# A change to a kernel

A Trainium2 kernel in raw Bass. Each change is traced through the code before it is run; then its result is given, and at the end why.

## The inputs

The reference program's inputs, by name, type and shape:

~~~text
L0_attn_x: float32 [8, 512, 256]
L0_attn_w_qkv: float32 [256, 768]
L0_attn_w_out: float32 [256, 256]
L0_attn_decay_param: float32 [16]
L0_ffn_router_w: float32 [32, 256]
L0_ffn_router_b: float32 [32]
L0_ffn_gate_w: float32 [32, 192, 256]
L0_ffn_up_w: float32 [32, 192, 256]
L0_ffn_down_w: float32 [32, 256, 192]
L0_ffn_shared_gate_w: float32 [192, 256]
L0_ffn_shared_up_w: float32 [192, 256]
L0_ffn_shared_down_w: float32 [256, 192]
~~~

## The kernel

This version passes the check below. Parts that the changes do not touch are left out, as marked.

~~~python
import concourse.bass as bass
from concourse import mybir
from contextlib import ExitStack
def moe_block(nc, x, w_qkv, w_out, decay_param, router_w, router_b, gate_w, up_w, down_w,
              shared_gate_w, shared_up_w, shared_down_w, w_late, out):
    f32, f16, i32, u32 = mybir.dt.float32, mybir.dt.float16, mybir.dt.int32, mybir.dt.uint32
    ALU = mybir.AluOpType
    ACT = mybir.ActivationFunctionType
    AX = mybir.AxisListType
    P = 128
    NB, S, H = x.shape
    T = NB * S
    NT = T // P
    TS = S // P
    HC = H // P
    HEADS = decay_param.shape[0]
    D = H // HEADS
    E, I, _ = gate_w.shape
    K = 4
# ... lines 20 to 22 left out
    GU = 2 * I
    GUW = HC * 2 * GU
    DNW = 4 * H
    EW = GUW + DNW
    NE = E + 1
    PREP = 3
    EARLY = PREP * NB
    ROUTED = T * K // P + E - 1
    TILES = NT + ROUTED
    ROUND = 4
    DEEP = 16
    XG = 7
    BATCH = 8
    FEW = 4
# ... lines 37 to 43 stand in the diff
    with ctx:
        def sb(name, shape, dt):
            return ctx.enter_context(nc.sbuf_tensor(name, shape, dt))
        def ps(name, shape, dt=f32):
            return ctx.enter_context(nc.psum_tensor(name, shape, dt))
        def sem(name):
            return ctx.enter_context(nc.semaphore(name))
        ACCS = 3
        xrow = nc.dram_tensor("xrow_scratch", [T, ROW // 2], f32, kind="Internal").ap()
        xlist = nc.dram_tensor("xlist_scratch", [E * CAP, ROW // 2], f32, kind="Internal").ap()
        acc = [nc.dram_tensor(f"acc{n}_scratch", [T + P, H], f32, kind="Internal").ap() for n in range(ACCS)]
        xrow_tiles = xrow.rearrange("(j p) w -> j p w", p=P)
# ... lines 56 to 61 stand in the diff
        out_v = out.rearrange("b (p j) h -> b p j h", j=TS)
        W = sb("W", [P, NE * EW], f16)
        LATE = (NE - EARLY) * EW // 2
        late = W[:, EARLY * EW:NE * EW].bitcast(f32)
        ARENA = 8448
        arena = sb("arena", [P, ARENA], f32)[:, :]
        def carver(region, size):
            at = [0]
            def carve(words):
                a = at[0]
                at[0] += words
                assert at[0] <= size, (at[0], size)
                return region[:, a:at[0]]
            return carve
        carve = carver(late, LATE)
        xnT = carve(HC * S).rearrange("p (c t) -> p c t", c=HC)
        wqkv_sb = carve(HC * 3 * H).rearrange("p (c n) -> p c n", c=HC)
        wout_sb = carve(HC * H).rearrange("p (c n) -> p c n", c=HC)
        kv = [carve(S) for _ in range(HC)]
        kphi = [carve(S) for _ in range(HC)]
        qks = [carve(S) for _ in range(HC)]
        qphi = [carve(S) for _ in range(HC)]
        ksum = [carve(S) for _ in range(HC)]
        kvsum = [carve(S) for _ in range(HC)]
# ... lines 86 to 88 left out
        xn = carve(TS * H).rearrange("p (j h) -> p j h", j=TS)
        head_sums = carve(P // D)
        minus16 = carve(P // 2).bitcast(f16)
# ... lines 92 to 94 left out
        carve = carver(arena, ARENA)
        gu_nat = carve(PREP * 3 * H).rearrange("p (e m h) -> p e m h", e=PREP, m=3)
        dn_nat = carve(PREP * HC * (I + IC)).rearrange("p (e c i) -> p e c i", e=PREP, c=HC)
        row_words = carve(TS * H).rearrange("p (j h) -> p j h", j=TS)
        rows = row_words.bitcast(f16)
        x_sb = [carve(TS * H).rearrange("p (j h) -> p j h", j=TS) for _ in range(2)]
        x1_sb = carve(TS * H).rearrange("p (j h) -> p j h", j=TS)
        xn2 = x1_sb
        xT2 = [carve(H).bitcast(f16).rearrange("p (s c t) -> p s c t", s=2, c=HC) for _ in range(2)]
        carve = carver(arena, ARENA)
        STAGES = 2
        PART_AT = [0, GU, 2 * GU, 2 * GU + 2 * H]
        PARTS = len(PART_AT) - 1
        stage = [[carve(PART_AT[p + 1] - PART_AT[p]) for p in range(PARTS)] for _ in range(STAGES)]
        owner_all = carve(LISTED)
        owner_i = carve(LISTED)[0:1].bitcast(i32)
        row_i = carve(LISTED)[0:1].bitcast(i32)
        counts, tiles, tile_end = carve(E), carve(E), carve(E)
        at_end, step_up = carve(E), carve(E)
        ended = [carve(E) for _ in range(2)]
        half_word = carve(I)
        matched, share, token = carve(DEEP * K), carve(DEEP), carve(DEEP).bitcast(i32)
        STAGED = PREP * (3 * H + HC * (I + IC))
# ... lines 118 to 125 stand in the diff
        aT = [carve(3 * P // 2).bitcast(f16).rearrange("p (n t) -> p n t", n=3) for _ in range(2)]
        sums = [[W[:, 2 * H * TS * (ACCS * b + n):2 * H * TS * (ACCS * b + n + 1)].bitcast(f32).rearrange("p (j h) -> p j h", j=TS)
                 for n in range(ACCS)] for b in range(NB)]
        ident32 = sb("ident32", [P, P], f32)
        ident16 = sb("ident16", [P, P], f16)
        decay_in = sb("decay_in", [HEADS, 1], f32)
        decay = sb("decay", [P, HC], f32)
        rb = sb("rb", [P, E], f32)
        rwT = sb("rwT", [P, HC, 2, E], f16)
        logits = sb("logits", [P, TS, E], f32)
        top8 = sb("top8", [P, TS, 8], f32)
        idx8 = sb("idx8", [P, TS, 8], u32)
        carrier = sb("carrier", [P, 1], f32)
        iota_i = top8[:, :, :].rearrange("p j k -> p (j k)").bitcast(i32)
        iota_e = sb("iota_e", [P, E], f32)
        row = sb("row", [P, 2], f32)
        before = sb("before", [P, P], f16)
        one16 = sb("one16", [P, 1], f16)
        ones16 = one16[:, :].to_broadcast([P, P])
        one = sb("one", [P, 1], f32)
        tiles_i = idx8[:, :, :].rearrange("p j k -> p (j k)").bitcast(i32)
        owner = sb("owner", [P, 2], f32)
        first = sb("first", [P, 2], f32)
        first_row = sb("first_row", [P, 2], f32)
        picks = sb("picks", [P, TS * K * E], f16)
        taken = sb("taken", [P, TS, E], f16)
        paired = logits[:, :, :].rearrange("p j e -> p (j e)").bitcast(f16).rearrange("p (j k e) -> p j k e", j=TS, k=2)
        seen = [sb(f"seen{n}", [P, TS, E], f16) for n in range(2)]
        rank = sb("rank", [P, TS * K], f32)
        dest = sb("dest", [P, K * NT], i32)
        LISTS = 4
        list_row = [sb(f"list_row{n}", [P, ROW // 2], f32) for n in range(LISTS)]
# ... lines 158 to 165 stand in the diff
        mv = [sb(f"mv{n}", [P, TS, 2], f32) for n in range(2)]
        vare = [sb(f"vare{n}", [P, TS], f32) for n in range(2)]
        rstd = [sb(f"rstd{n}", [P, TS], f32) for n in range(2)]
        headsel = x1_sb[0:HEADS, 1, :]
        ones_row = x1_sb[0:1, 2, 0:P]
        rw_nat = x1_sb[0:E, 0, :]
        rb_row = x1_sb[0:1, 3, 0:E]
        psT = [ps(f"psT{n}", [P, 512]) for n in range(3)]
        psK = ps("psK", [P, S])
# ... lines 175 to 181 stand in the diff
        psA = [bank[:, 0:3 * P // 2].bitcast(f16) for bank in (psV, psT[2])]
        psY = [psD[:, 0, 0:H], psD[:, 1, 0:H]]
        consts_loaded = sem("consts_loaded")
        wattn_loaded = sem("wattn_loaded")
        x_loaded = [sem(f"x_loaded{n}") for n in range(2)]
        residual_loaded = sem("residual_loaded")
        wstage_loaded = [sem(f"wstage_loaded{q}") for q in range(PREP)]
        minus_made = sem("minus_made")
        x1_stored = sem("x1_stored")
        xrow_stored = sem("xrow_stored")
# ... lines 192 to 228 left out
        ids_made, route_made = sem("ids_made"), sem("route_made")
        share_shifted, share_exp, share_done = sem("share_shifted"), sem("share_exp"), sem("share_done")
        exps_done, picks_made, taken_done, seen_done = sem("exps_done"), sem("picks_made"), sem("taken_done"), sem("seen_done")
        rank_ready, picks_ranked, rank_done, dest_done = sem("rank_ready"), sem("picks_ranked"), sem("rank_done"), sem("dest_done")
        pay_stored = sem("pay_stored")
        list_loaded = [sem(f"list_loaded{n}") for n in range(LISTS)]
        rows_listed = [sem(f"rows_listed{n}") for n in range(LISTS)]
        dump_stored, zeros_made, zeros_stored = sem("dump_stored"), sem("zeros_made"), sem("zeros_stored")
        chain = sem("chain")
        counts_ready, counts_kept, pads_made, pad_stored, pads_listed = sem("counts_ready"), sem("counts_kept"), sem("pads_made"), sem("pad_stored"), sem("pads_listed")
# ... lines 239 to 248 stand in the diff
        y_ready, y_done = sem("y_ready"), sem("y_done")
        sums_loaded = [sem(f"sums_loaded{b}") for b in range(NB)]
        pairs_added, sums_added, out_stored = sem("pairs_added"), sem("sums_added"), sem("out_stored")
        block = ctx.enter_context(nc.Block())
        def shared_tile(t):
            return 0 <= t < NT
        def routed_tile(t):
            return NT <= t < TILES
        def a_tile(t):
            return 0 <= t < TILES
        def listed(j):
            return rows_listed[j % LISTS], 16 * K * (j // LISTS + 1)
        LIST_FROM = [0, 0, 0] + [4 + 13 * n for n in range(NB - 2)] + [79]
        FETCHED = [(LIST_FROM[b] + 7) // K for b in range(NB + 2)]
        PADDED = [E * max(b - 1, 0) // (NB - 2) for b in range(NB + 1)]
        def y_sent(t):
            if shared_tile(t):
                return y_kept[t % ROUND], 16 * (t // ROUND + 1)
            return y_stored[t % ROUND], 16 * ((t - NT) // ROUND + 1)
# ... lines 268 to 282 left out
        def bank_of(kind, n):
            return psT[bank_at(kind, n)]
# ... lines 285 to 299 left out
                        eng.wait_ge(*evacuated(*other, b))
                        return
        def load_expert(eng, b, q):
            e = PREP * b + q - 1
            gate, up, down = (shared_gate_w, shared_up_w, shared_down_w) if e < 0 else (gate_w[e], up_w[e], down_w[e])
            for src, dst in ((gate[0:P], gu_nat[:, q, 0]), (gate[P:I], gu_nat[0:IC, q, 1]),
                             (up[0:P - IC], gu_nat[IC:P, q, 1]), (up[P - IC:I], gu_nat[:, q, 2]),
                             (down.rearrange("(c p) i -> p c i", p=P), dn_nat[:, q, :, 0:I]),
                             (down[:, P:I].rearrange("(c p) i -> p c i", p=P), dn_nat[:, q, :, I:I + IC])):
                eng.dma_start(dst, src).then_inc(wstage_loaded[q], 16)
# ... lines 310 to 315 stand in the diff
            return divmod(IN_LAST_PASS + k, PARTS) if 2 <= t and t % 4 != 1 and IN_LAST_PASS + k < PARTS * LATE_N else None
        WS = 256.0
        @block.sync
        def _(sp):
            row_at = [[sp.alloc_register(f"row_at{half}_{n}") for n in range(BATCH)] for half in range(2)]
            row_of = [0] * TILES
            def rows_of(batch):
                sp.load(row_at[batch % 2], row_i[0:1, BATCH * batch:BATCH * (batch + 1)])
                for n, r in enumerate(row_at[batch % 2][0:ROUTED - BATCH * batch]):
                    row_of[NT + BATCH * batch + n] = sp.snap(r, min_val=0, max_val=E * CAP - P)
            def load_late(n, p):
                if n >= STAGES:
                    sp.wait_ge(late_lo, PARTS * (n - STAGES) + p + 1)
                sp.dma_start(stage[n % STAGES][p], w_late[n][:, PART_AT[p]:PART_AT[p + 1]]).then_inc(late_loaded[n % STAGES][p], 16)
# ... lines 330 to 340 stand in the diff
                            sp.wait_ge(*listed(j))
# ... lines 342 to 348 stand in the diff
            for q in range(PREP):
                load_expert(sp, 0, q)
            sp.wait_ge(zeros_made, 1)
            for b in range(NB):
                sp.dma_start(acc_v[2][b], row_words).then_inc(zeros_stored, 16)
            sp.dma_start(acc[2][T:T + P], row_words[:, 0]).then_inc(zeros_stored, 16)
            def store_payload(b):
                sp.wait_ge(ids_made, b + 1)
                sp.wait_ge(share_done, b + 1)
                sp.dma_start(xrow_v[b][:, :, H:ROW // 2], payload).then_inc(pay_stored, 16)
            FIRST = XG
            def load_list(j):
# ... lines 361 to 366 left out
                sp.dma_start(list_row[j % LISTS][:, :], xrow_tiles[j]).then_inc(list_loaded[j % LISTS], 16)
            def step(st):
# ... lines 369 to 391 left out
                if st.before:
                    sp.wait_ge(split_done, 2 * b)
                    sp.dma_start(xrow_v[b - 1][:, :, 0:H], row_words).then_inc(xrow_stored, 16)
# ... lines 395 to 398 left out
                if b == 1:
                    sp.wait_ge(pads_made, 1)
                    sp.dma_start(pad_block, pad_row).then_inc(pad_stored, 16)
# ... lines 402 to 411 left out
                if b == 0:
                    for n in range(2):
                        sp.dma_start(acc[n][T:T + P], x[0, 0:P]).then_inc(dump_stored, 16)
            steps(step)
            AHEAD = XG - 1
            for t in range(TILES + ROUND):
# ... lines 418 to 424 left out
                if t % 5 in (0, 2) and FETCHED[NB + 1] + t // 5 * 2 + t % 5 // 2 < NT:
                    load_list(FETCHED[NB + 1] + t // 5 * 2 + t % 5 // 2)
                if shared_tile(t - 3):
                    sp.wait_ge(y_done, t - 2)
# ... lines 429 to 441 left out
        def w_halves(e, part):
            off = 2 * part * GU if part < HC else GUW
            width = GU if part < HC else 2 * H
            return W[:, e * EW + off:e * EW + off + width], W[:, e * EW + off + width:e * EW + off + 2 * width], width
        @block.gpsimd
        def _(pool):
# ... lines 448 to 453 left out
            nc.gpsimd.affine_select(out=ident32[:, :], in_=ident32[:, :], compare_op=ALU.not_equal, fill=1.0,
                                    base=0, pattern=[[-1, P]], channel_multiplier=1).then_inc(consts_made, 1)
            hv = headsel.rearrange("p (h d) -> p h d", d=D)
            nc.gpsimd.affine_select(out=hv, in_=hv, compare_op=ALU.not_equal, fill=1.0,
                                    base=0, pattern=[[-1, HEADS], [0, D]], channel_multiplier=1).then_inc(consts_made, 1)
            pool.wait_ge(consts_made, 4)
            nc.gpsimd.tensor_copy(ident16[:, :], ident32[:, :]).then_inc(consts_made, 1)
            nc.gpsimd.iota(iota_i, [[1, E]], base=0, channel_multiplier=0).then_inc(setup_pool, 1)
            nc.gpsimd.iota(tiles_i[:, 0:2], [[P, 2]], base=0, channel_multiplier=1).then_inc(setup_pool, 1)
            nc.gpsimd.memset(before[:, :], 1.0).then_inc(setup_pool, 1)
            nc.gpsimd.memset(payload, 0.0).then_inc(route_made, 1)
            nc.gpsimd.memset(one16[:, :], 1.0).then_inc(route_made, 1)
            nc.gpsimd.memset(one[:, :], 1.0).then_inc(route_made, 1)
            nc.gpsimd.memset(seen[0][:, :, :], 1 / TS).then_inc(route_made, 1)
            pool.wait_ge(setup_pool, 5)
            nc.gpsimd.tensor_copy(iota_e[:, :], iota_i).then_inc(route_made, 1)
            nc.gpsimd.tensor_copy(row[:, :], tiles_i[:, 0:2]).then_inc(route_made, 1)
            nc.gpsimd.affine_select(out=before[:, :], in_=before[:, :], compare_op=ALU.is_ge, fill=0.0,
# ... lines 472 to 478 stand in the diff
                nc.gpsimd.tensor_tensor(qks[0], qphi[0], ksum[0], ALU.mult).then_inc(qks_done, 1)
            def kv_sum_product(b, c):
                pool.wait_ge(kvsum_done, HC * b + c + 1)
                nc.gpsimd.tensor_tensor(kvsum[c], qphi[c], kvsum[c], ALU.mult).then_inc(qkv_done, 1)
            def root(n, b):
                pool.wait_ge(ln_vare[n], b + 1)
                if n == 0 and b >= 1:
                    pool.wait_ge(xn_ready, TS * b)
                nc.gpsimd.tensor_tensor(rstd[n][:, :], vare[n][:, :], mhalf[:, :], ALU.pow).then_inc(ln_rstd[n], 1)
                if n == 0:
                    pool.wait_ge(ln_less, b + 1)
                    pool.wait_ge(ln_rstd[0], b + 1)
                    nc.gpsimd.tensor_tensor(shift, less, rstd[0][:, :], ALU.mult).then_inc(ln_shift, 1)
            def list_rows(a, z, paced=False):
# ... lines 493 to 499 stand in the diff
                    nc.gpsimd.indirect_dma_start(xlist[:, :], bass.IndirectOffsetOnAxis(ap=dest[:, n:n + 1], axis=0),
                                                 list_row[j % LISTS][:, :], None).then_inc(rows_listed[j % LISTS], 16)
            def number_rows(b):
                if b >= 1:
                    pool.wait_ge(pay_stored, 16 * b)
                nc.gpsimd.iota(ids, [[P, TS], [0, 1]], base=P * TS * b, channel_multiplier=1).then_inc(ids_made, 1)
            def step(st):
                b = st.b
                def list_some(a, z):
                    if b >= 2:
# ... lines 510 to 534 left out
            list_rows(LIST_FROM[NB + 1], K * NT, paced=True)
# ... lines 536 to 538 left out
            for t in range(NT - ROUND, NT):
                pool.wait_ge(*y_sent(t))
            for t in range(NT, TILES):
                pool.wait_ge(token_copied, t - NT + 1)
                pool.wait_ge(y_done, t + 1)
                if t - ACCS >= NT:
                    pool.wait_ge(*y_sent(t - ACCS))
                nc.gpsimd.indirect_dma_start(acc[t % ACCS][:, :], bass.IndirectOffsetOnAxis(ap=token[:, (t - NT) % DEEP:(t - NT) % DEEP + 1], axis=0),
                                             y_sb[t % ROUND], None, compute_op=ALU.add).then_inc(y_stored[t % ROUND], 16)
        @block.scalar
        def _(act):
# ... lines 550 to 553 left out
            act.wait_ge(setup_mm, 1)
            nc.scalar.activation(decay[:, :], psT[0][:, 0:HC], ACT.Exp, scale=-1.0).then_inc(setup_act, 1)
            nc.scalar.activation(head_sums, psT[1][:, 0:P].rearrange("p (h d) -> p h d", d=D)[:, :, 0], ACT.Copy).then_inc(setup_act, 1)
            nc.scalar.activation(rb[:, :], psV[:, 0:E], ACT.Copy).then_inc(setup_act, 1)
            nc.scalar.activation(rwT[:, :, 0, :], psD[:, 0, 0:HC * E].rearrange("p (c e) -> p c e", c=HC), ACT.Copy).then_inc(setup_act, 1)
            nc.scalar.activation(minus16, ident32[:, :], ACT.Copy, scale=-1 / WS).then_inc(minus_made, 1)
            def act_tile(t):
                if t == 0:
                    share_out(NB - 1)
                if a_tile(t):
                    act.wait_ge(gu_ready, t + 1)
# ... lines 565 to 576 stand in the diff
                        act.wait_ge(xrow_stored, 16 * NB)
                    act.wait_ge(y_ready, t - 1)
                    if t - 2 >= ROUND:
                        act.wait_ge(*y_sent(t - 2 - ROUND))
                    if routed_tile(t - 2):
                        act.wait_ge(share_picked, t - 2 - NT + 1)
                        nc.scalar.activation(y_sb[(t - 2) % ROUND], psY[t % 2], ACT.Copy, scale=share[:, (t - 2 - NT) % DEEP:(t - 2 - NT) % DEEP + 1]).then_inc(y_done, 1)
                    else:
                        nc.scalar.activation(y_sb[(t - 2) % ROUND], psY[t % 2], ACT.Copy, scale=1 / WS).then_inc(y_done, 1)
                if late_part(t):
                    if t == 2:
# ... lines 588 to 590 left out
            def late_high(n, p):
                act.wait_ge(late_loaded[n % STAGES][p], 16 * (n // STAGES + 1))
                hi, _, _ = w_halves(EARLY + n, p)
                nc.scalar.activation(hi, stage[n % STAGES][p], ACT.Copy, scale=WS).then_inc(late_hi, 1)
            def share_out(b):
                act.wait_ge(share_shifted, b + 1)
                nc.scalar.activation(shares, shares, ACT.Exp).then_inc(share_exp, 1)
# ... lines 598 to 603 left out
            def xn_out(b):
                for c in range(HC):
                    act.wait_ge(xn_transposed, HC * b + c + 1)
                    nc.scalar.activation(xnT[:, c, :], psN[c][:, :], ACT.Copy).then_inc(xnT_ready, 1)
            def rows_hi(b, h):
                act.wait_ge(xn2_ready, TS * b + 2 * h + 2)
                nc.scalar.activation(rows[:, 2 * h:2 * h + 2, 0:H], xn2[:, 2 * h:2 * h + 2], ACT.Copy).then_inc(hi_done, 1)
            def prep_high(b, n):
                act.wait_ge(prep_transposed, 9 * b + n + 1)
                dst, _, width = w_halves(PREP * b + n // 3, n % 3)
                nc.scalar.activation(dst, bank_of("prep", n)[:, 0:width], ACT.Copy, scale=WS).then_inc(prep_hi, 1)
            def prep_low(b, n):
                act.wait_ge(prep_less, 9 * b + n + 1)
                _, dst, width = w_halves(PREP * b + n // 3, n % 3)
                nc.scalar.activation(dst, bank_of("prep", n)[:, 0:width], ACT.Copy, scale=WS).then_inc(prep_lo, 1)
# ... lines 619 to 630 left out
            def step(st):
# ... lines 632 to 637 left out
                if st.before:
                    act.wait_ge(den_inverted, b)
                    nc.scalar.activation(attn_words.rearrange("p (n d) -> p n d", d=D), rden[:, :].unsqueeze(2).to_broadcast([P, TS * HEADS, D]), ACT.Copy).then_inc(rden_spread, 1)
# ... lines 641 to 674 left out
                if st.before:
                    for j in range(TS):
                        act.wait_ge(xn2_transposed, TS * (b - 1) + j + 1)
                        nc.scalar.activation(xT2[j % 2].rearrange("p s c t -> p (s c t)"),
                                             bank_of("xn2", j)[:, 0:H].bitcast(f16), ACT.Copy).then_inc(xT2_ready, 1)
# ... lines 680 to 688 left out
        def _(dve):
            def norm_stats(n, src, b):
# ... lines 691 to 699 left out
                if n == 0:
                    nc.vector.tensor_scalar(less, mv[0][:, :, 0], -1.0, None, ALU.mult).then_inc(ln_less, 1)
# ... lines 702 to 711 left out
            def norm(n, dst, src, b, done):
                dve.wait_ge(ln_rstd[n], b + 1)
                for j in range(TS):
                    nc.vector.tensor_scalar(dst[:, j], src[:, j], mv[n][:, j, 0:1], rstd[n][:, j:j + 1],
                                            ALU.subtract, ALU.mult).then_inc(done, 1)
# ... lines 717 to 725 left out
            def split_rows(b):
                for h in range(2):
# ... lines 728 to 730 left out
                    nc.vector.tensor_tensor(rows[:, part, H:2 * H], xn2[:, part], rows[:, part, 0:H], ALU.subtract).then_inc(split_done, 1)
# ... lines 732 to 737 left out
            def k_sum(b, c):
                n = HC * b + c
                dve.wait_ge(kphi_done, n + 1)
                nc.vector.tensor_tensor_scan(ksum[c], decay[:, c:c + 1].to_broadcast([P, S]), kphi[c], 0.0, ALU.mult, ALU.add).then_inc(ksum_done, 1)
            def k_times_v(b, c):
# ... lines 743 to 745 left out
                nc.vector.tensor_tensor(kv[c], psV[:, :], kphi[c], ALU.mult).then_inc(kv_done, 1)
            def kv_sum(b, c):
                dve.wait_ge(kv_done, HC * b + c + 1)
                nc.vector.tensor_tensor_scan(kvsum[c], decay[:, c:c + 1].to_broadcast([P, S]), kv[c], 0.0, ALU.mult, ALU.add).then_inc(kvsum_done, 1)
            def step(st):
# ... lines 751 to 756 left out
                if st.before:
                    for c in range(HC):
# ... lines 759 to 761 left out
                        nc.vector.tensor_tensor(attnT[:, c, :], kvsum[c], psD[:, c, :], ALU.mult).then_inc(attn_done, 1)
# ... lines 763 to 768 left out
                if st.before:
                    for h in range(2):
# ... lines 771 to 773 left out
                        nc.vector.tensor_tensor(x1_sb[:, 2 * h:2 * h + 2], psD[:, h, :].rearrange("p (j h) -> p j h", h=H),
# ... lines 775 to 788 left out
                if st.now:
# ... lines 790 to 792 left out
                    nc.vector.tensor_tensor(qks[1], qphi[1], ksum[1], ALU.mult).then_inc(qks_made, 1)
# ... lines 794 to 816 left out
            def choose(b):
# ... lines 818 to 820 left out
                v.tensor_tensor(shares, top8[:, :, 0:K], top8[:, :, 0:1].to_broadcast([P, TS, K]), ALU.subtract).then_inc(share_shifted, 1)
                dve.wait_ge(topi_done, TS * (b + 1))
                v.tensor_copy(row_experts, idx8[:, :, 0:K]).then_inc(exps_done, 1)
            def count_rows(b):
                v = nc.vector
                dve.wait_ge(exps_done, b + 1)
                v.tensor_tensor(picks_v, iota_e[:, :].unsqueeze(1).unsqueeze(1).to_broadcast([P, TS, K, E]),
                                row_experts.unsqueeze(3).to_broadcast([P, TS, K, E]), ALU.is_equal).then_inc(picks_made, 1)
                dve.wait_ge(picks_made, b + 1)
                link(v.tensor_tensor(paired, picks_v[:, :, 0:2], picks_v[:, :, 2:K], ALU.add))
# ... lines 831 to 833 left out
            picks_v = picks[:, :].rearrange("p (j k e) -> p j k e", j=TS, k=K)
            ranked = picks[:, :].bitcast(mybir.dt.int16)
            ranked_v = ranked.rearrange("p (j k e) -> p j k e", j=TS, k=K)
            def rank_picks(b):
                v = nc.vector
                dve.wait_ge(rank_ready, b + 1)
                v.tensor_tensor(ranked_v, picks_v, rank_bank(b)[:, 0:TS * E].rearrange("p (j e) -> p j e", j=TS).unsqueeze(2).to_broadcast([P, TS, K, E]),
                                ALU.mult).then_inc(picks_ranked, 1)
                dve.wait_ge(picks_ranked, b + 1)
                v.tensor_reduce(rank[:, :], ranked.rearrange("p (n e) -> p n e", e=E), AX.X, ALU.add).then_inc(rank_done, 1)
            def place(b):
                v = nc.vector
                dve.wait_ge(rank_done, b + 1)
                v.scalar_tensor_tensor(dest[:, TS * K * b:TS * K * (b + 1)].rearrange("p (j k) -> p j k", k=K), row_experts, float(CAP), rank[:, :].rearrange("p (j k) -> p j k", k=K),
                                       ALU.mult, ALU.add).then_inc(dest_done, 1)
                dve.wait_ge(share_exp, b + 1)
                link(v.tensor_reduce(share_sum[:, :], shares, AX.X, ALU.add))
                link(v.reciprocal(share_sum[:, :], share_sum[:, :]))
                v.scalar_tensor_tensor(shares, shares, SCALE / WS, share_sum[:, :].unsqueeze(2).to_broadcast([P, TS, K]),
                                       ALU.mult, ALU.mult).then_inc(share_done, 1)
# ... lines 854 to 860 left out
            def end_tiles():
                v = nc.vector
                v.scalar_tensor_tensor(at_end[:, :], iota_e[:, :], float(CAP), counts[:, :], ALU.mult, ALU.add)
                link(v.tensor_copy(tiles[:, :], tiles_i[:, :]))
                link(v.tensor_tensor_scan(tile_end[:, :], one[:, :].to_broadcast([P, E]), tiles[:, :], 0.0, ALU.mult, ALU.add))
                link(v.scalar_tensor_tensor(at_end[:, :], tile_end[:, :], -float(P), at_end[:, :], ALU.mult, ALU.add))
                link(v.tensor_tensor(step_up[:, 0:E - 1], at_end[:, 1:E], at_end[:, 0:E - 1], ALU.subtract))
            def own_tiles(n):
                v = nc.vector
                link(v.tensor_scalar(ended[n][:, :], tile_end[:, :], row[:, n:n + 1], None, ALU.is_le, ALU.add, accum_out=owner[:, n:n + 1]))
                link(v.tensor_tensor(ended[n][:, 0:E - 1], ended[n][:, 0:E - 1], step_up[:, 0:E - 1], ALU.mult))
                link(v.tensor_reduce(first[:, n:n + 1], ended[n][:, 0:E - 1], AX.X, ALU.add))
            def place_tiles():
                v = nc.vector
                link(v.scalar_tensor_tensor(first[:, :], row[:, :], float(P), first[:, :], ALU.mult, ALU.add))
                link(v.tensor_scalar(first[:, :], first[:, :], at_end[:, 0:1], None, ALU.add))
                v.scalar_tensor_tensor(first_row[:, :], owner[:, :], float(E), first[:, :], ALU.is_lt, ALU.mult).then_inc(owner_done, 1)
            def tables_out():
                v = nc.vector
                dve.wait_ge(owner_turned, 1)
# ... lines 881 to 912 stand in the diff
                    place(NB - 1)
                    count_tiles()
                if t == 2:
                    end_tiles()
                if t in (3, 4):
                    own_tiles(t - 3)
                if t == 5:
                    place_tiles()
                if late_part(t - 1):
                    late_low(*late_part(t - 1))
                if a_tile(t):
                    dve.wait_ge(a_hi_done, t + 1)
# ... lines 925 to 930 stand in the diff
                dve.wait_ge(late_hi, PARTS * n + p + 1)
                hi, lo, _ = w_halves(EARLY + n, p)
                nc.vector.scalar_tensor_tensor(lo, stage[n % STAGES][p], WS, hi, ALU.mult, ALU.subtract).then_inc(late_lo, 1)
            dve.wait_ge(route_made, 7)
            steps(step)
            for t in range(TILES + 1):
                dve_tile(t)
            for b in range(NB):
                dve.wait_ge(sums_loaded[b], 16 * ACCS)
                nc.vector.tensor_tensor(sums[b][0], sums[b][0], sums[b][1], ALU.add).then_inc(pairs_added, 1)
# ... lines 941 to 943 left out
        def _(pe):
            pe.wait_ge(consts_made, 5)
            pe.wait_ge(consts_loaded, 48)
            for c in range(HC):
                nc.tensor.matmul(psT[0][:, c:c + 1], headsel[:, c * P:(c + 1) * P], decay_in[:, :], start=True, stop=True)
            nc.tensor.matmul(psT[1][:, 0:P], headsel[:, 0:P], headsel[:, 0:P], start=True, stop=True)
            nc.tensor.matmul(psV[:, 0:E], ones_row, rb_row, start=True, stop=True)
            for c in range(HC):
                last = nc.tensor.transpose(psD[:, 0, c * E:(c + 1) * E], rw_nat[:, c * P:(c + 1) * P], ident32[0:E, 0:E])
            last.then_inc(setup_mm, 1)
            def xn_in(b):
                pe.wait_ge(xn_ready, TS * b + TS)
                for c in range(HC):
                    if b >= 1:
                        pe.wait_ge((k_acted, q_acted)[c], HC * b)
                    for j in range(TS):
                        last = nc.tensor.transpose(psN[c][:, j * P:(j + 1) * P], xn[:, j, c * P:(c + 1) * P], ident32[:, :])
                    last.then_inc(xn_transposed, 1)
            def prep_in(st, n):
# ... lines 963 to 966 left out
                if part < HC:
                    for m in range(3):
                        last = nc.tensor.matmul(bank[:, m * P:(m + 1) * P], gu_nat[:, q, m, part * P:(part + 1) * P], ident32[:, :],
                                                start=(m == 0), stop=(m == 2), is_transpose=True)
                else:
                    for c in range(HC):
                        nc.tensor.matmul(bank[:, c * P:(c + 1) * P], dn_nat[:, q, c, 0:P], ident32[:, :],
                                         start=(c == 0), stop=False, is_transpose=True)
                        last = nc.tensor.matmul(bank[:, H + c * P:H + (c + 1) * P],
                                                dn_nat[:, q, c, P:I + IC], ident32[:, :],
                                                start=False, stop=(c == HC - 1), is_transpose=True)
                last.then_inc(prep_transposed, 1)
            def prep_minus_high(b, n):
                pe.wait_ge(prep_hi, 9 * b + n + 1)
                hi, _, width = w_halves(PREP * b + n // 3, n % 3)
                nc.tensor.matmul(bank_of("prep", n)[:, 0:width], minus16, hi, start=False, stop=True, skip_group_check=True).then_inc(prep_less, 1)
            def rank_rows(b):
# ... lines 984 to 996 left out
                for j in range(TS):
                    last = nc.tensor.matmul(out_all, ones16, seen[b % 2][:, j, :].unsqueeze(1).to_broadcast([P, TS, E]), start=False, stop=(j == TS - 1))
                last.then_inc(rank_ready, 1)
            def count():
                pe.wait_ge(seen_done, NB)
                pe.wait_ge(logits_done, NB + 1)
                for j in range(TS):
                    last = nc.tensor.matmul(psD[:, 0, 0:E], ones16, seen[NB % 2][:, j, :], start=(j == 0), stop=(j == TS - 1))
                last.then_inc(counts_ready, 1)
            def turn_owners():
                pe.wait_ge(owner_done, 1)
                for n in range(2):
                    width = min(P, LISTED - n * P)
# ... lines 1010 to 1020 stand in the diff
                pe.load(expert_at[batch % 2], owner_i[0:1, FEW * batch:FEW * (batch + 1)])
                for n, r in enumerate(expert_at[batch % 2][0:ROUTED - FEW * batch]):
                    at_of[NT + FEW * batch + n] = pe.snap(r, min_val=0, max_val=(E - 1) * EW)
            def weights(t, off, width, height=P):
                if shared_tile(t):
                    return W[0:height, off:off + width]
# ... lines 1027 to 1042 stand in the diff
                if t + 4 >= NT and (t + 4 - NT) % FEW == 0 and t + 4 < TILES:
                    experts_of((t + 4 - NT) // FEW)
# ... lines 1045 to 1052 stand in the diff
                if t == 2:
                    pe.wait_ge(picks_ranked, NB)
                if a_tile(t - 1):
                    u = (t - 1) % 2
                    pe.wait_ge(a_split, 2 * t)
                    if t == 8:
                        pe.wait_ge(tables_done, 2)
                    for n in range(3):
                        last = nc.tensor.transpose(psA[u][:, n * P:(n + 1) * P], halves[u][:, n * P:(n + 1) * P], ident16[:, :])
                    last.then_inc(a_turned, 1)
                if t == 2:
                    pe.wait_ge(counts_kept, 1)
                if a_tile(t - 2):
                    u = t % 2
                    pe.wait_ge(aT_done, t - 1)
                    parts = ((0, 0, P), (1, 1, P), (2, 0, P), (0, 2, P), (1, 3, P))
                    for n, (part, q, height) in enumerate(parts):
                        last = nc.tensor.matmul(psY[u], aT[u][0:height, part], weights(t - 2, GUW + q * H, H, height), start=(n == 0), stop=(n == len(parts) - 1))
                    last.then_inc(y_ready, 1)
                if t == 7:
                    turn_owners()
                if routed_tile(t + 1):
                    for part in range(2 * HC):
                        pe.lower_ap(weights(t + 1, part * GU, GU))
            def hold_clock(n, bank=psV[:, :]):
                for _ in range(n):
                    nc.tensor.matmul(bank, ident16[:, :], W[:, 0:S], start=True, stop=True)
            def project(dst, st, c, which, acted, ready):
                n = HC * st.b + c
                if not (isinstance(n, int) and n == 0):
                    pe.wait_ge(acted, n)
                for h in range(HC):
                    last = nc.tensor.matmul(dst[:, :], wqkv_sb[:, h, which * H + c * P:which * H + (c + 1) * P], xnT[:, h, :],
                                            start=(h == 0), stop=(h == HC - 1))
                last.then_inc(ready, 1)
            def step(st):
# ... lines 1089 to 1107 left out
                if st.before:
                    pe.wait_ge(rden_spread, b)
                    for c in range(HC):
                        for j in range(TS):
                            last = nc.tensor.transpose(psD[:, c, j * P:(j + 1) * P], rden_rows[:, j, c * P:(c + 1) * P], ident32[:, :])
                    last.then_inc(rden_turned, 1)
# ... lines 1114 to 1121 left out
                if st.before:
                    pe.wait_ge(attn_done, HC * b)
                    for j in range(TS):
                        for c in range(HC):
                            last = nc.tensor.matmul(psD[:, j // 2, (j % 2) * H:(j % 2 + 1) * H], attnT[:, c, j * P:(j + 1) * P],
                                                    wout_sb[:, c, :], start=(c == 0), stop=(c == HC - 1))
                        if j % 2:
                            last.then_inc(proj_ready, 1)
# ... lines 1130 to 1155 left out
                else:
                    for j in range(TS):
# ... lines 1158 to 1164 left out
                        bank = bank_of("xn2", j)[:, 0:H].bitcast(f16)
                        for s in range(2):
                            for c in range(HC):
                                last = nc.tensor.transpose(bank[:, (s * HC + c) * P:(s * HC + c + 1) * P],
                                                           rows[:, j, s * H + c * P:s * H + (c + 1) * P], ident16[:, :])
                        last.then_inc(xn2_transposed, 1)
# ... lines 1171 to 1175 left out
            def route(b, j):
# ... lines 1177 to 1180 left out
                for sx, sw in ((0, 0), (0, 1), (1, 0)):
                    for c in range(HC):
                        last = nc.tensor.matmul(psD[:, 0, j * E:(j + 1) * E], xT2[j % 2][:, sx, c, :], rwT[:, c, sw, :],
                                                start=(n == 0), stop=(n == 3 * HC - 1))
                        n += 1
                last.then_inc(logits_ready, 1)
            def den(b):
# ... lines 1188 to 1190 left out
                for c in range(HC):
                    for j in range(TS):
                        n = j * HEADS + c * P // D
                        last = nc.tensor.matmul(psD[:, 0, n:n + P // D], qks[c][:, j * P:(j + 1) * P], head_sums, start=True, stop=True)
                last.then_inc(den_ready, 1)
# ... lines 1196 to 1231 left out
~~~

## The check

Each version is built for the chip and then run in the instruction-level simulator with its race detector on. The run must end, and the outputs must be finite and agree with the reference within bounds. A version can fail by a data race, a semaphore race, a deadlock, NaN or inf, wrong values, a read of memory that it has not written, or a refusal by the build. The simulator fills memory that was never written with NaN and refuses most reads of bytes that still belong to an earlier tile.

## Change 1, to the kernel above

~~~diff
--- before.py
+++ after.py
@@ -37,7 +37,7 @@
     LISTED = (ROUTED + BATCH - 1) // BATCH * BATCH
     CAP = T + P
     ROW = 2 * H + 32
-    ID_AT, SHARE_AT, EXP_AT = 2 * H, 2 * H + 8, 2 * H + 16
+    ID_AT, SHARE_AT, EXP_AT = 0, 8, 16
     SCALE = 1.8
     xv = x.rearrange("b (j p) h -> b p j h", p=P)
     ctx = ExitStack()
@@ -56,6 +56,7 @@
         xrow_v = xrow.rearrange("(b j p) w -> b p j w", j=TS, p=P)
         x1_v = acc[0][0:T].rearrange("(b j p) h -> b p j h", j=TS, p=P)
         xlist_e = xlist.rearrange("(e c) w -> e c w", c=CAP)
+        xlist16, xrow16 = xlist.bitcast(f16), xrow.bitcast(f16).rearrange("(j p) w -> j p w", p=P)
         pad_block = nc.dram_tensor("pad_scratch", [P, ROW // 2], f32, kind="Internal").ap()
         acc1_tiles = acc[1][0:T].rearrange("(j p) h -> j p h", p=P)
         acc_v = [a[0:T].rearrange("(b p j) h -> b p j h", p=P, j=TS) for a in acc]
@@ -118,8 +119,8 @@
         carve = carver(arena[:, STAGED:], ARENA - STAGED)
         y_sb = [carve(H) for _ in range(ROUND)]
         xg_words = [carve(ROW // 2) for _ in range(XG)]
-        xg = [words.bitcast(f16) for words in xg_words]
-        xT = [carve(H).bitcast(f16).rearrange("p (s c t) -> p s c t", s=2, c=HC) for _ in range(2)]
+        xT = [words[:, 0:H].bitcast(f16).rearrange("p (n t) -> p n t", t=P) for words in xg_words]
+        tail = [words[:, H:ROW // 2] for words in xg_words]
         gate = carve(I)
         act32 = [carve(I) for _ in range(2)]
         halves = [words.bitcast(f16) for words in (half_word, carve(I))]
@@ -158,8 +159,8 @@
         pad_row = list_row[0][:, :]
         payload = sb("payload", [P, TS * (ROW // 2 - H)], f32)[:, :].rearrange("p (j w) -> p j w", j=TS)
         ids = payload[:, :, 0:1].bitcast(i32)
-        shares = payload[:, :, SHARE_AT // 2 - H:SHARE_AT // 2 - H + K]
-        row_experts = payload[:, :, EXP_AT // 2 - H:EXP_AT // 2 - H + K]
+        shares = payload[:, :, SHARE_AT // 2:SHARE_AT // 2 + K]
+        row_experts = payload[:, :, EXP_AT // 2:EXP_AT // 2 + K]
         share_sum = sb("share_sum", [P, TS], f32)
         mhalf = sb("mhalf", [P, TS], f32)
         stats = [sb(f"stats{n}", [P, TS, 6], f32) for n in range(2)]
@@ -175,7 +176,6 @@
         psQ = ps("psQ", [P, S])
         psV = ps("psV", [P, S])
         psD = ps("psD", [P, 2, S])
-        psX = [psT[0][:, 0:H].bitcast(f16), psT[1][:, 0:H].bitcast(f16)]
         psG = [psK, psQ]
         psN = [psK, psQ]
         psO = psT[2][:, 3 * P // 2:]
@@ -239,10 +239,11 @@
         owner_done, owner_turned, tables_done = sem("owner_done"), sem("owner_turned"), sem("tables_done")
         late_loaded = [[sem(f"late_loaded{n}_{p}") for p in range(PARTS)] for n in range(STAGES)]
         late_hi, late_lo = sem("late_hi"), sem("late_lo")
-        xg_loaded = [sem(f"xg_loaded{c}") for c in range(XG)]
+        xT_loaded = [sem(f"xT_loaded{c}") for c in range(XG)]
+        tail_loaded = [sem(f"tail_loaded{c}") for c in range(XG)]
         y_kept = [sem(f"y_kept{c}") for c in range(ROUND)]
         y_stored = [sem(f"y_stored{c}") for c in range(ROUND)]
-        x_turned, xT_done, share_picked, token_copied = sem("x_turned"), sem("xT_done"), sem("share_picked"), sem("token_copied")
+        share_picked, token_copied = sem("share_picked"), sem("token_copied")
         gu_ready, silu_done, a_done = sem("gu_ready"), sem("silu_done"), sem("a_done")
         a_hi_done, a_split = sem("a_hi_done"), sem("a_split")
         a_turned, aT_done = sem("a_turned"), sem("aT_done")
@@ -310,6 +311,8 @@
         def staged(b):
             return 16 * 6 * (b + 1)
         LATE_N = NE - EARLY
+        def tails_in(t):
+            return 16 * len(range(t, NT - 1, -XG))
         IN_LAST_PASS = STAGES * PARTS
         def late_part(t):
             k = t - 2 - (t - 2) // 4
@@ -330,11 +333,11 @@
             def load_tile(t):
                 c = t % XG
                 if t >= XG:
-                    sp.wait_ge(x_turned, t - XG + 1)
+                    sp.wait_ge(gu_ready, t - XG + 1)
                     if routed_tile(t - XG):
                         sp.wait_ge(share_picked, t - XG - NT + 1)
                 if shared_tile(t):
-                    sp.dma_start(xg_words[c][:, 0:H], xrow_tiles[t][:, 0:H]).then_inc(xg_loaded[c], 16)
+                    sp.dma_start_transpose(xT[c], xrow16[t][:, 0:2 * H]).then_inc(xT_loaded[c], 16)
                 else:
                     if t == NT:
                         for j in range(NT - LISTS, NT):
@@ -342,7 +345,8 @@
                         sp.wait_ge(pads_listed, 16 * E)
                     if (t - NT) % BATCH == 0:
                         rows_of((t - NT) // BATCH)
-                    sp.dma_start(xg_words[c], xlist[bass.ds(row_of[t], P)]).then_inc(xg_loaded[c], 16)
+                    sp.dma_start_transpose(xT[c], xlist16[bass.ds(row_of[t], P), 0:2 * H]).then_inc(xT_loaded[c], 16)
+                    sp.dma_start(tail[c], xlist[bass.ds(row_of[t], P), H:ROW // 2]).then_inc(tail_loaded[c], 16)
             sp.dma_start(x_sb[0], xv[0]).then_inc(x_loaded[0], 16)
             sp.dma_start(wqkv_sb, w_qkv.rearrange("(c p) n -> p c n", p=P)).then_inc(wattn_loaded, 16)
             sp.dma_start(x_sb[1], xv[1]).then_inc(x_loaded[1], 16)
@@ -472,7 +476,7 @@
                                     base=-1, pattern=[[1, P]], channel_multiplier=-1).then_inc(route_made, 1)
             nc.gpsimd.memset(pad_row, 0.0).then_inc(setup_pool, 1)
             pool.wait_ge(setup_pool, 6)
-            nc.gpsimd.iota(pad_row[:, ID_AT // 2:ID_AT // 2 + 1].bitcast(i32), [[0, 1]], base=T, channel_multiplier=1).then_inc(pads_made, 1)
+            nc.gpsimd.iota(pad_row[:, H + ID_AT // 2:H + ID_AT // 2 + 1].bitcast(i32), [[0, 1]], base=T, channel_multiplier=1).then_inc(pads_made, 1)
             def k_sum_product(b):
                 pool.wait_ge(qphi_done, HC * b + 1)
                 pool.wait_ge(ksum_done, HC * b + 1)
@@ -493,7 +497,7 @@
                 for n in range(a, z):
                     j = n // K
                     if paced:
-                        pool.wait_ge(x_turned, (n - a) // 2 + 2)
+                        pool.wait_ge(gu_ready, (n - a) // 2 + 1)
                     if n % K == 0:
                         pool.wait_ge(list_loaded[j % LISTS], 16 * (j // LISTS + 1))
                         pool.wait_ge(dest_done, j // TS + 1)
@@ -565,12 +569,10 @@
                     if t >= 1:
                         act.wait_ge(a_done, t)
                     nc.scalar.activation(gate, psG[t % 2][:, 0:I], ACT.Silu, scale=1 / WS).then_inc(silu_done, 1)
-                if a_tile(t - 1):
-                    u = (t - 1) % 2
-                    act.wait_ge(a_turned, t)
-                    nc.scalar.activation(aT[u].rearrange("p n t -> p (n t)"), psA[u], ACT.Copy).then_inc(aT_done, 1)
                 if a_tile(t):
                     act.wait_ge(a_done, t + 1)
+                    if t >= 2:
+                        act.wait_ge(a_turned, t - 1)
                     nc.scalar.activation(halves[t % 2][:, 0:I], act32[t % 2], ACT.Copy).then_inc(a_hi_done, 1)
                 if a_tile(t - 2):
                     if t == 2:
@@ -881,32 +883,30 @@
                 link(v.tensor_copy(owner_all[:, :], psO[:, 0:LISTED]))
                 v.tensor_scalar(owner_i[:, :], owner_all[0:1, :], float(E - 1), float(EW), ALU.min, ALU.mult).then_inc(tables_done, 1)
                 v.tensor_copy(row_i[:, :], psO[0:1, LISTED:2 * LISTED]).then_inc(tables_done, 1)
-            def turn_out(t):
-                dve.wait_ge(x_turned, t + 1)
-                nc.vector.tensor_copy(xT[t % 2].rearrange("p s c t -> p (s c t)"), psX[t % 2]).then_inc(xT_done, 1)
+            def aT_out(t):
+                dve.wait_ge(a_turned, t + 1)
+                nc.vector.tensor_copy(aT[t % 2].rearrange("p n t -> p (n t)"), psA[t % 2]).then_inc(aT_done, 1)
             def share_pick(t):
                 if routed_tile(t):
                     if t - NT >= DEEP:
                         dve.wait_ge(y_done, t - DEEP + 1)
                         dve.wait_ge(*y_sent(t - DEEP))
                     n = (t - NT) % DEEP
-                    came = xg[t % XG]
-                    nc.vector.tensor_copy(token[:, n:n + 1], came[:, ID_AT:ID_AT + 2].bitcast(i32)).then_inc(token_copied, 1)
-                    nc.vector.scalar_tensor_tensor(matched[:, n * K:(n + 1) * K], came[:, EXP_AT:EXP_AT + 2 * K].bitcast(f32), owner_all[:, t - NT:t - NT + 1],
-                                                   came[:, SHARE_AT:SHARE_AT + 2 * K].bitcast(f32), ALU.is_equal, ALU.mult,
+                    came = tail[t % XG]
+                    dve.wait_ge(tail_loaded[t % XG], tails_in(t))
+                    nc.vector.tensor_copy(token[:, n:n + 1], came[:, ID_AT // 2:ID_AT // 2 + 1].bitcast(i32)).then_inc(token_copied, 1)
+                    nc.vector.scalar_tensor_tensor(matched[:, n * K:(n + 1) * K], came[:, EXP_AT // 2:EXP_AT // 2 + K], owner_all[:, t - NT:t - NT + 1],
+                                                   came[:, SHARE_AT // 2:SHARE_AT // 2 + K], ALU.is_equal, ALU.mult,
                                                    accum_out=share[:, n:n + 1]).then_inc(share_picked, 1)
             def dve_tile(t):
                 if t == 0:
                     choose(NB - 1)
-                    turn_out(0)
                     count_rows(NB - 1)
-                if a_tile(t + 1):
-                    turn_out(t + 1)
                 if a_tile(t):
                     dve.wait_ge(silu_done, t + 1)
                     nc.vector.scalar_tensor_tensor(act32[t % 2], psG[t % 2][:, I:GU], 1 / WS, gate, ALU.mult, ALU.mult).then_inc(a_done, 1)
-                if a_tile(t + 1):
-                    share_pick(t + 1)
+                if a_tile(t - 1):
+                    aT_out(t - 1)
                 if t == 0:
                     rank_picks(NB - 1)
                 if t == 1:
@@ -925,6 +925,8 @@
                     both = halves[t % 2]
                     nc.vector.tensor_tensor(both[:, I:2 * P], act32[t % 2][:, P:I], both[:, P:I], ALU.subtract).then_inc(a_split, 1)
                     nc.vector.tensor_tensor(both[:, 2 * P:3 * P], act32[t % 2][:, 0:P], both[:, 0:P], ALU.subtract).then_inc(a_split, 1)
+                if a_tile(t + 1):
+                    share_pick(t + 1)
                 if t == 7:
                     tables_out()
             def late_low(n, p):
@@ -1010,11 +1012,6 @@
                     nc.tensor.matmul(psO[:, n * P:n * P + width], owner[:, n:n + 1].to_broadcast([P, P]), ident32[:, 0:width], start=True, stop=True)
                     last = nc.tensor.transpose(psO[0:1, LISTED + n * P:LISTED + n * P + width], first_row[0:width, n:n + 1] if width < P else first_row[:, n:n + 1], ident32[0:width, 0:width])
                 last.then_inc(owner_turned, 1)
-            def turn_in(t):
-                pe.wait_ge(xg_loaded[t % XG], 16 * (t // XG + 1))
-                for n in range(2 * HC):
-                    last = nc.tensor.transpose(psX[t % 2][:, n * P:(n + 1) * P], xg[t % XG][:, n * P:(n + 1) * P], ident16[:, :])
-                last.then_inc(x_turned, 1)
             expert_at = [[pe.alloc_register(f"expert_at{half}_{n}") for n in range(FEW)] for half in range(2)]
             at_of = [0] * TILES
             def experts_of(batch):
@@ -1027,16 +1024,15 @@
                 return W[0:height, bass.ds(at_of[t] + (EW + off), width)]
             def pe_tile(t):
                 if t == 0:
-                    turn_in(0)
                     hold_clock(7)
                 if t == NT:
                     pe.wait_ge(late_lo, PARTS * LATE_N)
                 if a_tile(t):
-                    pe.wait_ge(xT_done, t + 1)
+                    pe.wait_ge(xT_loaded[t % XG], 16 * (t // XG + 1))
                     n = 0
                     for sx, sw in ((0, 0), (0, 1), (1, 0)):
                         for h in range(HC):
-                            last = nc.tensor.matmul(psG[t % 2][:, 0:GU], xT[t % 2][:, sx, h], weights(t, (2 * h + sw) * GU, GU),
+                            last = nc.tensor.matmul(psG[t % 2][:, 0:GU], xT[t % XG][:, sx * HC + h], weights(t, (2 * h + sw) * GU, GU),
                                                     start=(n == 0), stop=(n == 3 * HC - 1))
                             n += 1
                     last.then_inc(gu_ready, 1)
@@ -1045,8 +1041,6 @@
                 if routed_tile(t):
                     for q in range(4):
                         pe.lower_ap(weights(t, GUW + q * H, H))
-                if a_tile(t + 1):
-                    turn_in(t + 1)
                 if t == 0:
                     rank_rows(NB - 1)
                     count()
~~~

### Trace

1. The diff, hunk by hunk.
 - ID_AT, SHARE_AT and EXP_AT become 0, 8, 16, relative to the row's tail.
 - `xlist16` and `xrow16` are f16 views of two DRAM scratches.
 - `xT` becomes seven views of `xg_words[c][:, 0:H]`. `tail` is words H onward. The old two `xT` buffers go, so `gate`, `act32`, `halves[1]` and `aT` move down.
 - `shares` and `row_experts` use new offsets; `psX` goes.
 - Semaphores `xT_loaded` and `tail_loaded` arrive; `xg_loaded`, `x_turned` and `xT_done` go. `tails_in` is added.
 - `load_tile` uses DMA transposes, plus a tail DMA for routed tiles.
 - The `pad_row` id offset and Pool pacing change.
 - The `aT` copy moves from ACT to DVE; ACT gets an `a_turned` wait.
 - `share_pick` moves to after the splits and waits on `tail_loaded`.
 - PE loses `turn_in` and waits on `xT_loaded`.

2. Offsets. H = 256 gives ROW//2 = 272 words. Old share offset: (512+8)/2 - 256 = 4; new 8//2 = 4. Experts: 8 both ways. Pad id: old word 256, new H + 0 = 256. In `share_pick`, `came` has 16 fp32 words: id 0:1, shares 4:8, experts 8:12. All match the payload layout.

3. Transpose shape. The source is 128 token rows by 512 f16: the high half, then the low half. The destination is [128, 4, 128], block n holding columns 128n..128n+127. PE reads `xT[t % XG][:, sx * HC + h]`, the index n = s*HC + c that the removed PE transposes used. Legality: the Trainium skill's DMA page asks for HWDGE, SBUF destination, 2-byte dtype, partitions a multiple of 16 and 32-byte alignment. The queue is SP and the dtype f16. Slot pitch is 1088 = 34*32 bytes, and the first slot lies at word 4864 of the arena, so alignment follows the arena's base. A row register on the source and a three-dimensional destination are not ruled out there, and the skill does not say more.

4. Two transposing streams corrupt each other, that page warns. Here every transpose is on SP; Pool's indirect DMAs scatter plain rows. One stream only.

5. Arena overlap. STAGED = 3*(768 + 2*256) = 3840. `y_sb` is 3840..4864 and slots 4864..6768, as before. `gate` is now 6768..6960, `act32` to 7344, `halves[1]` to 7536, `aT` to 7920. `gate` therefore covers the end of `x_sb[1]` (4864+1024..6912) and the start of `x1_sb`, 48 words. Does ACT write `gate` at t = 0 while DVE still reads `xn2` there? Formerly PE waited `xT_done`, putting DVE's step work before. Now `gate` follows `gu_ready` 1, hence all earlier PE instructions. PE transposes `rows` of the last batch into the xn2 bank before pe_tile(0), and those rows are completed by DVE's `split_done` instructions, the last readers of `xn2`. The exact wait is in left-out lines, but that operand requires one independently of the change. `x_sb` was consumed earlier still.

6. `psG` reuse. Matmuls of tile t overwrite `psG[t % 2]`, read by tile t-2's silu and product. The lost `xT_done` wait once covered this. In pe_tile(t-1), `pe.wait_ge(a_split, 2 * t)` becomes 2(t-1), meaning splits of tile t-2 are finished, and these follow `a_done` of t-2, which follows its silu. For t = 2: pe_tile(1) waits for 2, the two splits of tile 0. For t = 0 and 1 the banks `psK` and `psQ` hold projections whose consumers feed earlier PE waits such as `attn_done`. Whether `rank_bank` ever names them is in left-out lines.

7. Slot reuse. Tile 7 goes into slot 0 after `gu_ready` >= 1, whose matmuls read xT[0]. `xT_loaded[0]` must reach 32 for tile 7. Routed tail: with NT = 32, tile 32 is slot 4, `tails_in(32)` = 16 and tile 39 gives 32. Reload of 39 waits for `share_picked` >= 1, from tile 32's second DVE instruction. No two loads on one semaphore overlap.

8. aT on DVE. dve_tile(t) runs `aT_out(t-1)`, waiting `a_turned` >= t, set in pe_tile(t). The buffer `aT[(t-1)%2]` was last read by y matmuls of tile t-3 in pe_tile(t-1), ahead of those transposes; the TensorE page states that matmuls complete in order. `psA` is refilled for tile t-1 after pe_tile(t-1) waited `aT_done` >= t-2, covering tile t-3. The last copy, TILES-1, falls in dve_tile(TILES), inside `range(TILES + 1)`.

9. `halves`. ACT overwrites `halves[t%2]` only after `a_turned` >= t-1, that is tile t-2 transposed. DVE's split follows `a_hi_done`. Both halves are covered.

10. Owner tables in `psT[2]`. `turn_owners` at t = 7 follows `aT_done` >= 6, tile 5's copy out of that bank. Tile 7's transposes at t = 8 wait `tables_done` 2, so DVE's reads of `psO` are over.

11. Cycles. ACT(t) needs DVE's product(t) and pe_tile(t-1); DVE's `aT_out(t-1)` needs pe_tile(t)'s transposes, which need splits(t-1). Splits(t) need ACT's copy, which precedes ACT's `y_ready` wait. `y_ready` needs `aT_out(t-2)` from dve_tile(t-1). No loop. At t = 0, `choose` and `count_rows` precede `rank_picks`, and PE issues `rank_rows` after gu(0), whose input is only a DMA.

12. Pacing. LIST_FROM fits NB = 8: n runs 79..127, so the largest wait is 48//2 + 1 = 25 on `gu_ready`. Tiles to 31 load without the lists. List 31 is fetched at SP's t = 25 and its slot needs listed(27), n = 111, `gu_ready` 17. Both are reachable before tile 32's load.

13. Late share pick. `share_pick(t+1)` ends dve_tile(t). Its consumers are ACT at t+3, Pool and SP's reload seven tiles later, so moving it after the splits blocks none. `owner_all` is written at t = 7, long before tile 32.

14. Weighing: no fault was found. The riskiest new access is PE overwriting `psG` without `xT_done`; `pe.wait_ge(a_split, 2 * t)` of the preceding tile closes it. Residual doubt sits with the builder's acceptance of the register-addressed transpose and the hidden `rank_bank`. The forecast is a pass.

Verdict before the run: it passes the check (chance of passing: 75 in 100).

### Result

The version failed with a data race.

~~~text
PsumBankConflict: PSUM bank conflict (core 0): PE WRITE(psD) and the earlier Activation READ(psD) both use PSUM bank 6, partitions 0-31, and nothing orders them: the earlier instruction is Activation instruction #933 and engine PE is only synchronized with Activation instructions through #932.
Prior Instruction I-7424 : ACT Activation wait:S[share_picked]>=157 out=[dt.float32@arena_set+3840:[[8448, 128], [1, 256]]] in=[dt.float32@psD_set:[[1024, 128], [1, 256]], 0, dt.float32@arena_set+3532:[[8448, 128], [1, 1]], 0] func=ActivationFunctionType.Copy  update:S[y_done]++1
Current Instruction I-23376 :  PE Matmult wait:S[aT_done]>=191 out=[dt.float32@psD_set:[[1024, 128], [1, 256]]] in=[dt.float16@W_set:R[PE_tmp_23335][[84480, 128], [1, 256]], dt.float16@arena_set+15072:[[16896, 128], [1, 128]]] start_tensor_calc=True stop_tensor_calc=False tile_size=(128, 128) tile_position=(0, 0) 
~~~

## Trying a fix

The PE write waits `aT_done` >= 191 = t - 1, so it is `pe_tile(192)`, tile 190, into `psY[0]`. The ACT read waits `share_picked` >= 157, so it is tile 188's `y_sb` copy from `psY[0]` in `act_tile(190)`. W's 84480 columns give E = 32 and TILES = 191. Up to t = 191, `a_split` >= 2 * t implies ACT's half copy of tile t - 1, issued after tile t - 4's `y_sb` copy. At t = 192 `a_tile(t - 1)` is false. `aT_done` formerly came from `act_tile(191)`; `aT_out` on DVE now raises it, knowing ACT only through tile 190's half copy, which precedes the read. PE must wait for tile t - 4's `y_done`, count t - 3. A wait at the write keeps the copy on DVE.

~~~diff
--- before.py
+++ after.py
@@ -1060,4 +1060,6 @@
                     u = t % 2
                     pe.wait_ge(aT_done, t - 1)
+                    if t >= 4:
+                        pe.wait_ge(y_done, t - 3)
                     parts = ((0, 0, P), (1, 1, P), (2, 0, P), (0, 2, P), (1, 3, P))
                     for n, (part, q, height) in enumerate(parts):
~~~

Each tile raises `y_done` once, in ACT order, so t - 3 covers tile t - 4, the previous reader of `psY[u]`. That copy needs only `y_ready` from `pe_tile(t - 2)`, older stores and its share pick, so no cycle arises. Before t = 192 the order was already implied. Later increments follow the counted ones on ACT, so the semaphore stays safe. The main risk is a second fault in the left-out final sums, which come after this point. Chance of passing: 88 in 100.

The patched version passed the check.

The run confirms that the ordered version passes the simulator; the patched version was not run on a chip. The patch cures the fault: at t = 192 the PE now waits for `y_done` 189. From t = 4 to 191 the printed `a_split` chain already gives that order, so the wait adds none there. The `aT` copy stays on DVE. The printed lines show no other place to mend.

## Why change 1 failed

The Trainium skill's PSUM page gives the rule that decides the case: two engines that touch one bank and quadrant must be ordered, a read against a write included. In the passing kernel the order came from ACT's own queue: `act_tile(t - 1)` raised `aT_done` after `act_tile(t - 2)` had emptied `psY[u]`. A chip would be exposed too (not run): `PSUM_COLLISION`, or tile 188 overwritten if `y_sent` holds ACT back.

The trace in hindsight. No step asked when `psY` may be refilled. Step 8 looked at the copy moved to DVE and checked `aT` and `psA`, but not what else `aT_done` had ordered while ACT raised it. It even noted that "The last copy, TILES-1, falls in dve_tile(TILES)" and checked only that the loop reaches it. The `if a_tile(t):` guard around the `silu_done` wait shows that this trip has no such wait before the copy, and pe_tile prints no `y_done` wait.

Step 11 traced what `y_ready` needs, for cycles, and did not follow the emptying on to the next `psY` write. Step 14 therefore named `psG` as the riskiest access and found no fault. Step 6's closure of `psG` by the `a_split` wait holds on the printed lines.

To carry over. When a copy and its semaphore move to another engine, list every buffer that the old engine's program order protected through that semaphore. Test the drain trips of the loop, where guarded waits that still gave the order fall away.
